# A change to a kernel

A Trainium2 kernel in raw Bass. Each change is traced through the code before it is run; then its result is given, and at the end why.

## The inputs

The reference program's inputs, by name, type and shape:

~~~text
x: float32 [1, 4096, 512]
ctx_1024: float32 [1, 3202, 512]
L0_xattn_W_q: float32 [512, 128]
L0_xattn_W_k: float32 [512, 128]
L0_xattn_W_v: float32 [512, 128]
L0_xattn_W_o: float32 [128, 512]
L0_xattn_w1: float32 [512, 512]
L0_xattn_b1: float32 [512]
L0_xattn_w2: float32 [512, 512]
L0_xattn_b2: float32 [512]
L1_xattn_Wq: float32 [512, 512]
L1_xattn_Wkv: float32 [1024, 512]
L1_xattn_Wo: float32 [512, 512]
L1_xattn_bo: float32 [512]
L1_xattn_ln_q_g: float32 [512]
L1_xattn_ln_q_b: float32 [512]
L1_xattn_ln_kv_g: float32 [512]
L1_xattn_ln_kv_b: float32 [512]
L1_xattn_W1: float32 [2048, 512]
L1_xattn_b1: float32 [2048]
L1_xattn_W2: float32 [512, 2048]
L1_xattn_b2: float32 [512]
~~~

## The kernel

This version passes the check below. Parts that the changes do not touch are left out, as marked.

~~~python
from contextlib import ExitStack, contextmanager
import concourse.bass as bass
from concourse import mybir
F32 = mybir.dt.float32
F32R = mybir.dt.float32r
ALU = mybir.AluOpType
ACT = mybir.ActivationFunctionType
AX = mybir.AxisListType
P = 128
D = 512
KT = D // P
T = 4096
NB = 512
S = 3202
ST = -(-S // P)
SPAD = ST * P
LN_EPS = 1e-5
def f32(ap):
    return ap.bitcast(F32)
@contextmanager
def phase(nc, name):
    with ExitStack() as ctx:
        sems = []
        def sb(n, shape, dt):
            return ctx.enter_context(nc.sbuf_tensor(f"{name}_{n}", shape, dt))
        def ps(n, shape):
            return ctx.enter_context(nc.psum_tensor(f"{name}_{n}", shape, F32))
        def sem(n):
            sems.append(nc.alloc_semaphore(f"{name}_{n}"))
            return sems[-1]
# ... lines 31 to 33 left out
def split_weights(nc, sem, name, jobs):
    PIECE = 2048
# ... lines 36 to 40 left out
    with ExitStack() as inner:
        stage = inner.enter_context(nc.sbuf_tensor(f"{name}_stage", [P, 2, PIECE], F32))
        loaded = [sem(f"w_loaded{i}") for i in range(2)]
        hi_done, lo_done = sem("w_hi_done"), sem("w_lo_done")
        block = inner.enter_context(nc.Block())
        @block.sync
        def _(sp):
            for i, (src, _, _, w) in enumerate(pieces):
                if i >= 2:
                    sp.wait_ge(lo_done, i - 1)
                sp.dma_start(stage[:, i % 2, 0:w], src).then_inc(loaded[i % 2], 16)
        @block.scalar
        def _(act):
            for i, (_, hi, _, w) in enumerate(pieces):
                act.wait_ge(loaded[i % 2], 16 * (i // 2 + 1))
                act.activation(hi, stage[:, i % 2, 0:w], ACT.Copy).then_inc(hi_done, 1)
        @block.vector
        def _(dve):
            for i, (_, hi, lo, w) in enumerate(pieces):
                dve.wait_ge(loaded[i % 2], 16 * (i // 2 + 1))
                dve.wait_ge(hi_done, i + 1)
                dve.tensor_tensor(lo, stage[:, i % 2, 0:w], f32(hi), ALU.subtract).then_inc(lo_done, 1)
def rows(w, width):
    return [w[k * P:(k + 1) * P, 0:width] for k in range(w.shape[0] // P)]
def weight(nc, ctx, name, kt, width):
    hi = ctx.enter_context(nc.sbuf_tensor(f"{name}_hi", [P, kt, width], F32R))
    lo = ctx.enter_context(nc.sbuf_tensor(f"{name}_lo", [P, kt, width], F32R))
    return hi, lo
def weight_jobs(w, dram):
    return [(src, w[0][:, k, :], w[1][:, k, :]) for k, src in enumerate(rows(dram, dram.shape[1]))]
def project(nc, name, x, tokens, weights, outs, ln=None, places=None):
    RING = 4
    full, rest = divmod(tokens, NB)
    rest_pad = -(-rest // P) * P
    BLOCKS = full + (rest > 0)
    LOOPS = (full - 1) // 2
    def products(width):
        found = []
        for src, wname, kind, dst in outs:
            if kind == "heads":
                found += [(src, wname, kind, dst, t) for t in range(width // P)]
            else:
                found += [(src, wname, kind, dst, m) for m in range(weights[wname].shape[1] // P)]
        return found
    STORE = 16 * (P // outs[0][3].shape[3] if outs[0][2] == "items" else 1)
    R = len(products(NB))
    uses = [len(range(s, R, RING)) for s in range(RING)]
    def split_before(n, i):
        kinds = [p[2] for p in products(NB)]
        in_slot = [u for u in range(i % RING, R, RING) if kinds[u] != "heads"]
        return n * len(in_slot) + len([u for u in in_slot if u < i])
    if ln is None:
        XL, NDVE, XH, NACT = 1, 1, 1, 1
        XT_READ = XL
    else:
        XL, XC, SQL, RSTD, XN, Z, ZL = 1, 2, 3, 4, 5, 5 + KT, 6 + KT
        XH, SQ, SQH, STD, ZH = 1, 2, 3, 4, 5
        NDVE, NACT = ZL, ZH
        XT_READ = XC
    with phase(nc, name) as (ctx, sb, ps, sem):
        W = {n: weight(nc, ctx, f"{name}_{n}", KT, w.shape[1]) for n, w in weights.items()}
        split_weights(nc, sem, name, [j for n, w in weights.items() for j in weight_jobs(W[n], w)])
# ... lines 103 to 122 left out
        def width(n):
            return (rest, rest_pad) if isinstance(n, int) and n == full else (NB, NB)
        def blocks(eng):
            with eng.Fori(0, LOOPS) as i:
                yield i * 2, 0, i, True, True
                yield i * 2 + 1, 1, i, True, True
            for n in range(2 * LOOPS, BLOCKS):
                yield n, n % 2, n // 2, n + 1 < BLOCKS, n + 2 < BLOCKS
        def slot(n, i):
            return i % RING, n * uses[i % RING] + i // RING
        def halves(s, kind, dst, wp):
            return out[s][:, 0:wp], out[s][:, NB:NB + wp], prod[s][:, 0:wp]
        def interleave(n, j, more, stages, do_product):
            todo = list(stages) if more else []
            made = products(width(n)[1])
            for i, p in enumerate(made):
                while todo and todo[0][0] * len(made) <= i:
                    todo.pop(0)[1](n + 1, 1 - j)
                do_product(n, j, i, *p)
            for _, f in todo:
                f(n + 1, 1 - j)
        block = ctx.enter_context(nc.Block())
        @block.sync
        def _(sp):
            if ln is not None:
                sp.dma_start(gb[:, 0, :], ln[0][:, :]).then_inc(const_loaded, 16)
                sp.dma_start(gb[:, 1, :], ln[1][:, :]).then_inc(const_loaded, 16)
            def load(n, j):
                w = width(n)[0]
                sp.dma_start(xt[j][:, :, 0:w],
                             x.rearrange("(k p) t -> p k t", p=P)[:, :, bass.ds(n * NB, w)]).then_inc(x_loaded[j], 16)
            def store(n, j, i, src, wn, kind, dst, m):
                s, before = slot(n, i)
                wp = width(n)[1]
                sp.wait_ge(lo_done[s], before + 1)
                if kind == "rows":
                    pairs = [(dst[:, m * P:(m + 1) * P, bass.ds(n * NB, wp)].rearrange("s p c -> p s c"), slice(0, P))]
                elif kind == "items":
                    hd = dst.shape[3]
                    pairs = [(dst[m * P // hd + g, bass.ds(n, 1)].rearrange("o s r c -> r (o s) c"),
                              slice(g * hd, (g + 1) * hd)) for g in range(P // hd)]
                else:
                    H, hd = dst.shape[0], dst.shape[3]
                    to = dst[:, :, bass.ds(n * (NB // P) + m, 1), :].rearrange("h p t d -> p h (t d)")
                    sp.dma_start(to, f32(out[s][:, 0:H * hd]).rearrange("p (h d) -> p h d", h=H)).then_inc(stored[s], 16)
                    return
                of = f32(out[s][:, 0:2 * NB]).rearrange("p (s c) -> p s c", s=2)
                for to, at in pairs:
                    sp.dma_start(to, of[at, :, 0:wp]).then_inc(stored[s], 16)
            load(0, 0)
            load(1, 1)
            for n, j, _, more, two in blocks(sp):
                if two:
                    sp.wait_ge(dve_steps, n * NDVE + XT_READ)
                    load(n + 2, j)
                for i, p in enumerate(products(width(n)[1])):
                    store(n, j, i, *p)
            tail = len(products(rest_pad)) if rest else 0
            for s in range(RING):
                count = full * uses[s] + len(range(s, tail, RING))
                if count:
                    sp.wait_ge(stored[s], STORE * count)
        @block.scalar
        def _(act):
            def split(n, j):
                w = width(n)[0]
                act.wait_ge(x_loaded[j], (n + 2 - j) * 8)
                if not isinstance(n, int) or n > 1:
                    act.wait_ge(prod_done[(R - 1) % RING], (n - 1) * uses[(R - 1) % RING])
                act.activation(raw[j][0][:, :, 0:w], xt[j][:, :, 0:w], ACT.Copy).then_inc(act_steps, 1)
            def squares(n, j):
                w = width(n)[0]
                act.wait_ge(dve_steps, n * NDVE + XC)
                act.activation(sq[:, :, 0:w], xc[:, :, 0:w], ACT.Square).then_inc(act_steps, 1)
                act.wait_ge(act_steps, n * NACT + SQ)
                act.activation(sqh[:, :, 0:w], sq[:, :, 0:w], ACT.Copy).then_inc(act_steps, 1)
            def deviation(n, j):
                w = width(n)[0]
                act.wait_ge(stats_done, n * 2 + 2)
                act.activation(std[:, 0:w], var[:, 0:w], ACT.Sqrt, bias=eps[:, 0:1]).then_inc(act_steps, 1)
            def split_normed(n, j):
                w = width(n)[0]
                act.wait_ge(dve_steps, n * NDVE + Z)
                act.activation(normed[j][0][:, :, 0:w], xc[:, :, 0:w], ACT.Copy).then_inc(act_steps, 1)
            def evacuate(n, j, i, src, wn, kind, dst, m):
                s, before = slot(n, i)
                act.wait_ge(prod_done[s], before + 1)
                act.wait_ge(stored[s], before * STORE)
                if kind == "heads":
                    w = dst.shape[0] * dst.shape[3]
                    act.activation(f32(out[s][:, 0:w]), prod[s][:, 0:w], ACT.Copy).then_inc(lo_done[s], 1)
                    return
                hi, _, y = halves(s, kind, dst, width(n)[1])
                act.activation(hi, y, ACT.Copy).then_inc(hi_done[s], 1)
            stages = [(0, split)]
            if ln is not None:
                act.wait_ge(consts_done, 3)
                stages += list(zip(places["act"], (squares, deviation, split_normed)))
            for _, f in stages:
                f(0, 0)
            for n, j, _, more, _ in blocks(act):
                interleave(n, j, more, stages, evacuate)
        @block.vector
        def _(dve):
            def step(n, k, ins, wait=True):
                ins.then_inc(dve_steps, 1)
                if wait:
                    dve.wait_ge(dve_steps, n * NDVE + k)
            def split(n, j):
                w, wp = width(n)
                if wp > w:
                    dve.wait_ge(prod_done[(R - 1) % RING], (n - 1) * uses[(R - 1) % RING])
                    for t in raw[j] + (normed[j] if ln is not None else ()):
                        dve.memset(f32(t[:, :, w:wp]), 0.0)
                dve.wait_ge(act_steps, n * NACT + XH)
                step(n, XL, dve.tensor_tensor(raw[j][1][:, :, 0:w], xt[j][:, :, 0:w], f32(raw[j][0][:, :, 0:w]),
                                              ALU.subtract), False)
            def centre(n, j):
                w = width(n)[0]
                dve.wait_ge(stats_done, n * 2 + 1)
                step(n, XC, dve.tensor_tensor(xc[:, :, 0:w], xt[j][:, :, 0:w],
                                              mean[:, 0:w].unsqueeze(1).to_broadcast([P, KT, w]), ALU.subtract), False)
            def split_squares(n, j):
                w = width(n)[0]
                dve.wait_ge(act_steps, n * NACT + SQH)
                step(n, SQL, dve.tensor_tensor(sql[:, :, 0:w], sq[:, :, 0:w], f32(sqh[:, :, 0:w]), ALU.subtract), False)
            def norm(n, j):
                w = width(n)[0]
                dve.wait_ge(act_steps, n * NACT + STD)
                step(n, RSTD, dve.reciprocal(rstd[:, 0:w], std[:, 0:w]))
                step(n, XN, dve.tensor_tensor(sq[:, :, 0:w], xc[:, :, 0:w],
                                              rstd[:, 0:w].unsqueeze(1).to_broadcast([P, KT, w]), ALU.mult))
                for k in range(KT):
                    step(n, XN + k + 1, dve.tensor_scalar(xc[:, k, 0:w], sq[:, k, 0:w], gb[:, 0, k:k + 1],
                                                          gb[:, 1, k:k + 1], ALU.mult, ALU.add), False)
            def split_normed(n, j):
                w = width(n)[0]
                dve.wait_ge(act_steps, n * NACT + ZH)
                step(n, ZL, dve.tensor_tensor(normed[j][1][:, :, 0:w], xc[:, :, 0:w], f32(normed[j][0][:, :, 0:w]),
                                              ALU.subtract), False)
            def evacuate(n, j, i, src, wn, kind, dst, m):
                if kind == "heads":
                    return
                s, _ = slot(n, i)
                hi, lo, y = halves(s, kind, dst, width(n)[1])
                dve.wait_ge(hi_done[s], split_before(n, i) + 1)
                dve.tensor_tensor(lo, y, f32(hi), ALU.subtract).then_inc(lo_done[s], 1)
            stages = [(0, split)]
            if ln is not None:
                dve.memset(eps[:], LN_EPS).then_inc(consts_done, 1)
                dve.memset(inv_d[:], 1.0 / D).then_inc(consts_done, 1)
                dve.wait_ge(consts_done, 2)
                dve.tensor_copy(inv_dr[:], inv_d[:]).then_inc(consts_done, 1)
                dve.wait_ge(const_loaded, 32)
                stages += list(zip(places["dve"], (centre, split_squares, norm, split_normed)))
            for _, f in stages:
                f(0, 0)
            for n, j, _, more, _ in blocks(dve):
                interleave(n, j, more, stages, evacuate)
        @block.tensor
        def _(pe):
            def statistic(stat, parts, n, w):
                for i in range(2 * KT):
                    mm = pe.matmul(stat[:, 0:w], inv_dr[:], parts[i // KT][:, i % KT, 0:w],
                                   start=(i == 0), stop=(i == 2 * KT - 1))
                mm.then_inc(stats_done, 1)
            def find_mean(n, j):
                pe.wait_ge(dve_steps, n * NDVE + XL)
                statistic(mean, raw[j], n, width(n)[0])
            def find_variance(n, j):
                pe.wait_ge(dve_steps, n * NDVE + SQL)
                statistic(var, (sqh, sql), n, width(n)[0])
            def product(n, j, i, src, wn, kind, dst, m):
                s, before = slot(n, i)
                wp = width(n)[1]
                if i == 0:
                    pe.wait_ge(dve_steps, n * NDVE + NDVE)
                pe.wait_ge(lo_done[s], before)
                xs, ws = (raw if src == "raw" else normed)[j], W[wn]
                terms = [(k, a, b) for k in range(KT) for a, b in ((0, 0), (0, 1), (1, 0))]
                for t, (k, a, b) in enumerate(terms):
                    if kind == "heads":
                        c = ws[a].shape[2]
                        o, l, r = prod[s][:, 0:c], xs[b][:, k, m * P:(m + 1) * P], ws[a][:, k, :]
                    else:
                        o, l, r = prod[s][:, 0:wp], ws[a][:, k, m * P:(m + 1) * P], xs[b][:, k, 0:wp]
                    mm = pe.matmul(o, l, r, start=(t == 0), stop=(t == len(terms) - 1))
                mm.then_inc(prod_done[s], 1)
            stages = []
            if ln is not None:
                pe.wait_ge(consts_done, 3)
                stages = list(zip(places["pe"], (find_mean, find_variance)))
            for _, f in stages:
                f(0, 0)
            for n, j, _, more, _ in blocks(pe):
                interleave(n, j, more, stages, product)
GROUPS = ST // 2
SCORES = [([0, 1, 2] * ST)[:ST], ([0, 2, 1] * ST)[:ST]]
CHUNKS = 4
UNITS = (NB // P) * CHUNKS
QB = T // NB
class Layout:
    def __init__(self, hd):
        self.hd = hd
        self.data = 3 * hd
        self.C = self.data + 1
        if hd <= 16:
            self.ROWS, self.SIDE, self.SUMS = 64, 4, 4
            self.slots = [[(c, t) for c, t in enumerate(range(4 * i, min(4 * i + 4, ST)))] for i in range(-(-ST // 4))]
            self.batches = [[i] for i in range(len(self.slots))]
            self.at = {0: (5, True), 2: (6, True), 4: (0, False), 6: (1, False), 8: (2, False), 10: (3, False),
                       12: (4, False)}
            self.copy_at = 3
            self.units_at = (0, 2, 3, 5, 6, 8, 10, 11, 13, 15, 16, 18, 19, 21, 23, 24)
            self.early = 8
        else:
            self.ROWS, self.SIDE, self.SUMS = 128, 3, 1
            self.slots = [[(0, 3 * i), (1, 3 * i + 1), (2, 3 * i + 2), (3, ("one", 3 * i))] for i in range(8)]
            self.slots.append([(0, 24), (1, 25), (3, ("sum", None))])
            self.batches = [[0, 1], [2, 3], [4, 5], [6, 7], [8]]
            self.at = {1: (3, True), 3: (4, True), 5: (0, False), 8: (1, False), 11: (2, False)}
            self.copy_at = 4
            self.units_at = (0, 2, 3, 4, 6, 7, 8, 10, 11, 12, 15, 17, 18, 21, 23, 24)
            self.early = 6
        self.HALVES = P // self.ROWS
        self.COLS = SPAD // self.HALVES
        self.NBATCH = len(self.batches)
        tiles = [[t for i in b for _, t in self.slots[i] if not isinstance(t, tuple)] for b in self.batches]
        self.opens = {min(ts): b for b, ts in enumerate(tiles)}
        self.closes = [max(ts) for ts in tiles]
    def key_tile(self, t):
        return t % self.HALVES, t // self.HALVES
    def chunk(self, c):
        if self.HALVES == 1:
            wide = -(-S // (2 * CHUNKS)) * 2
            lo, hi = c * wide, min((c + 1) * wide, S)
            return [(0, at, min(NB, hi - at), at - lo) for at in range(lo, hi, NB)]
        a = self.COLS // CHUNKS
        rest = S - self.COLS
        b = -(-rest // (2 * CHUNKS)) * 2
        return [(0, c * a, a, NB - a), (1, c * b, min(b, rest - c * b), NB)]
class Item:
    def __init__(self, pair, k, qb, j, half, starts=False, next_k=None, next2_k=None, first=False, last=False,
                 final_head=False, last_two=False):
        self.final_head, self.last_two = final_head, last_two
        self.pair, self.k, self.qb, self.j = pair, k, qb, j
        self.h = pair * 2 + k
        self.n = self.h * QB + qb
        self.use = self.h * (QB // 2) + half
        self.prev_use = self.use if j == 1 else self.use - 1
        self.next_use = self.use if j == 0 else self.use + 1
        self.prev_k = 1 - k if starts else k
        self.next_k = k if next_k is None else next_k
        self.next2_k = k if next2_k is None else next2_k
        self.starts_head, self.opens_next = starts, next2_k is not None and next_k is None
        self.first, self.last = first, last
ADDS = 10
def attention(nc, name, H, hd, q, k, v, row, acc_out, sums_out):
    SCALE = float(hd) ** -0.5
    L = Layout(hd)
    ROWS, HALVES, C, ROW = L.ROWS, L.HALVES, L.C, L.data
    SIDE, SUMS, NBATCH = L.SIDE, L.SUMS, L.NBATCH
    APART = SUMS == 1
    PAIRS = H // 2
    LAST_KEYS = S - (ST - 1) * P
    EARLY = L.early
    ACC_ROWS = P if not APART else 3 * 32 + 1
    with phase(nc, name) as (ctx, sb, ps, sem):
        kt = [sb(f"k{i}", [P, L.COLS], F32R) for i in range(2)]
        vt = [sb(f"v{i}", [P, ST, 32], F32) for i in range(2)]
        qt = [sb(f"q{i}", [P, NB], F32R) for i in range(2)]
        qm = [sb(f"qm{i}", [P, NB], F32R) for i in range(2)]
        prob = sb("prob", [P, ST, NB], F32)
        acc_sb = [sb(f"acc_sb{i}", [P, NB], F32) for i in range(2)]
        maxes = [sb(f"maxes{i}", [P, NB // P, CHUNKS], F32) for i in range(2)]
        negmax = [sb(f"negmax{i}", [P, NB // P], F32R) for i in range(2)]
        if APART:
            ones = sb("ones", [P, 1], F32)
            added, total = sb("added", [P, 2, NB], F32), sb("total", [P, NB], F32)
        score = [ps(f"score{i}", [P, NB]) for i in range(3)]
        mscore = [ps(f"mscore{i}", [P, 2 * NB]) for i in range(2)]
        acc = ps("acc", [P, NB])
        k_loaded = [sem(f"k_loaded{i}") for i in range(2)]
        v_loaded = [sem(f"v_loaded{i}") for i in range(2)]
        q_loaded = [sem(f"q_loaded{i}") for i in range(2)]
        qm_loaded = [sem(f"qm_loaded{i}") for i in range(2)]
        row_stored = [sem(f"row_stored{i}") for i in range(2)]
        row_loaded = [sem(f"row_loaded{i}") for i in range(2)]
        filled = sem("filled")
        score_done, exp_done, pv_done = sem("score_done"), sem("exp_done"), sem("pv_done")
        unit_done, unit_read, neg_done = sem("unit_done"), sem("unit_read"), sem("neg_done")
        add_done, acc_copied = sem("add_done"), sem("acc_copied")
        acc_stored = [sem(f"acc_stored{i}") for i in range(2)]
        LOADS = 16 * 3 * HALVES
        STORED = 16 * (SIDE + SUMS)
        def items(eng):
            def pair(p, first, last):
                for kk in range(2):
                    final = last and kk == 1
                    yield Item(p, kk, 0, 0, 0, starts=True, first=first and kk == 0, final_head=final)
                    with eng.Fori(0, QB // 2 - 2) as i:
                        yield Item(p, kk, i * 2 + 1, 1, i)
                        yield Item(p, kk, i * 2 + 2, 0, i + 1)
                    yield Item(p, kk, QB - 3, 1, QB // 2 - 2)
                    yield Item(p, kk, QB - 2, 0, QB // 2 - 1, next2_k=1 - kk, last_two=final)
                    yield Item(p, kk, QB - 1, 1, QB // 2 - 1, next_k=1 - kk, next2_k=1 - kk, last=final, last_two=final)
            yield from pair(0, True, False)
            with eng.Fori(1, PAIRS - 1) as p:
                yield from pair(p, False, False)
            yield from pair(PAIRS - 1, False, True)
        def score_free(it, t):
            b = SCORES[it.j][t]
            same = [u for u in range(t) if SCORES[it.j][u] == b]
            if same:
                return it.n * ST + same[-1] + 1
            if it.first:
                return None
            return it.n * ST + max(u for u in range(ST) if SCORES[1 - it.j][u] == b) + 1 - ST
        def units_of(it, half_step):
            if half_step not in L.units_at:
                return None
            u = L.units_at.index(half_step) + EARLY
            if u < UNITS:
                return None if it.last else (1, u)
            return None if it.last_two else (2, u - UNITS)
        FILLS, REFILLS, TOP = [], [], []
        for i in range(2):
            FILLS.append((vt[i][:], 0.0))
            for half in range(HALVES):
                at = half * ROWS + ROW // 32 * 32
                valid = min(L.COLS, S - half * L.COLS)
                FILLS.append((f32(kt[i][at:at + 32, 0:valid]), 1.0))
                if valid < L.COLS:
                    FILLS.append((f32(kt[i][at:at + 32, valid:L.COLS]), 0.0))
            if not APART:
                REFILLS.append((vt[i][:, 0:ST - 1, hd:hd + 1], 1.0))
                TOP.append((vt[i][0:LAST_KEYS, ST - 1, hd:hd + 1], 1.0))
        if APART:
            FILLS.append((ones[:], 1.0))
        NFILL = len(FILLS) + len(REFILLS) + len(TOP)
        q_items = q.rearrange("h b s r c -> (h b) s r c")
        block = ctx.enter_context(nc.Block())
        @block.sync
        def _(sp):
            def load_kv(h, kk):
                rows = bass.ds(h * hd, hd)
                for half in range(HALVES):
                    for i, part in enumerate((0, 1, 0)):
                        at = half * ROWS + i * hd
                        sp.dma_start(f32(kt[kk][at:at + hd, :]),
                                     k[part, rows, half * L.COLS:(half + 1) * L.COLS]).then_inc(k_loaded[kk], 16)
                sp.dma_start(vt[kk][:, :, 0:hd],
                             v[bass.ds(h, 1)].rearrange("o p t d -> p (o t) d")).then_inc(v_loaded[kk], 16)
            def load_q(tile, n, loaded):
                for half in range(HALVES):
                    for i, part in enumerate((0, 0, 1)):
                        at = half * ROWS + i * hd
                        sp.dma_start(f32(tile[at:at + hd, :]),
                                     q_items[bass.ds(n, 1), part].rearrange("o r c -> (o r) c")).then_inc(loaded, 16)
            def move_row(n, j, use):
                sp.wait_ge(neg_done, n + 1)
                sp.dma_start(row[j, :].rearrange("(p t) -> p t", p=P), f32(negmax[j][:])).then_inc(row_stored[j], 16)
                sp.wait_ge(row_stored[j], use * 16 + 16)
                for half in range(HALVES):
                    at = half * ROWS + ROW
                    sp.dma_start(f32(qt[j][at:at + 1, :]), row[j:j + 1, :]).then_inc(row_loaded[j], 16)
            def store(h, qb, j, n):
                sp.wait_ge(acc_copied, n + 1)
                cols = bass.ds(qb * NB, NB)
                for i in range(SIDE):
                    sp.dma_start(acc_out[i, bass.ds(h * hd, hd), cols],
                                 acc_sb[j][i * 32:i * 32 + hd, :]).then_inc(acc_stored[j], 16)
                for i in range(SUMS):
                    at = 3 * 32 if APART else i * 32 + hd
                    sp.dma_start(sums_out[i, bass.ds(h, 1), cols],
                                 acc_sb[j][at:at + 1, :]).then_inc(acc_stored[j], 16)
            sp.wait_ge(filled, NFILL)
            load_q(qm[0], 0, qm_loaded[0])
            load_kv(0, 0)
            load_q(qm[1], 1, qm_loaded[1])
            load_q(qt[0], 0, q_loaded[0])
            load_kv(1, 1)
            move_row(0, 0, 0)
            for it in items(sp):
                if not it.last:
                    if not it.first:
                        sp.wait_ge(score_done, it.n * ST)
                    load_q(qt[1 - it.j], it.n + 1, q_loaded[1 - it.j])
                if not it.last_two:
                    sp.wait_ge(neg_done, it.n + 1)
                    load_q(qm[it.j], it.n + 2, qm_loaded[it.j])
                if not it.first:
                    if it.starts_head:
                        store(it.h - 1, QB - 1, 1 - it.j, it.n - 1)
                    else:
                        store(it.h, it.qb - 1, 1 - it.j, it.n - 1)
                if it.starts_head and not it.first and not it.final_head:
                    load_kv(it.h + 1, 1 - it.k)
                if not it.last:
                    move_row(it.n + 1, 1 - it.j, it.next_use)
                if it.last:
                    store(it.h, it.qb, it.j, it.n)
            for j in range(2):
                sp.wait_ge(acc_stored[j], H * (QB // 2) * STORED)
        @block.gpsimd
        def _(pool):
            for it in items(pool) if APART else ():
                base = it.n * ADDS
                for i in range(1, 8):
                    pool.wait_ge(exp_done, it.n * ST + 3 * i + 3)
                    if i == 1:
                        if not it.first:
                            pool.wait_ge(add_done, base)
                        pool.tensor_tensor(added[:], prob[:, 1:3], prob[:, 4:6], ALU.add).then_inc(add_done, 1)
                    else:
                        pool.wait_ge(add_done, base + i - 1)
                        pool.tensor_tensor(added[:], added[:], prob[:, 3 * i + 1:3 * i + 3],
                                           ALU.add).then_inc(add_done, 1)
                pool.wait_ge(exp_done, it.n * ST + ST)
                pool.wait_ge(add_done, base + 7)
                pool.tensor_tensor(added[:, 0], added[:, 0], prob[:, 24], ALU.add).then_inc(add_done, 1)
                pool.tensor_tensor(added[0:LAST_KEYS, 1], added[0:LAST_KEYS, 1], prob[0:LAST_KEYS, 25],
                                   ALU.add).then_inc(add_done, 1)
                pool.wait_ge(add_done, base + 9)
                if not it.first:
                    pool.wait_ge(pv_done, it.n * NBATCH)
                pool.tensor_tensor(total[:], added[:, 0], added[:, 1], ALU.add).then_inc(add_done, 1)
        @block.scalar
        def _(act):
            def copy_acc(n, j, use):
                act.wait_ge(pv_done, n * NBATCH + NBATCH)
                act.wait_ge(acc_stored[j], use * STORED)
                act.activation(acc_sb[j][0:ACC_ROWS, :], acc[0:ACC_ROWS, :], ACT.Copy).then_inc(acc_copied, 1)
            def exp(it, t):
                act.wait_ge(score_done, it.n * ST + t + 1)
                if t in L.opens and not it.first:
                    b = L.opens[t]
                    act.wait_ge(pv_done, it.n * NBATCH - NBATCH + b + 1)
                    if APART:
                        act.wait_ge(add_done, it.n * ADDS - ADDS + 2 * b + 1)
                act.activation(prob[:, t], score[SCORES[it.j][t]][:], ACT.Exp, scale=SCALE).then_inc(exp_done, 1)
            for it in items(act):
                for s in range(GROUPS):
                    if s == L.copy_at and not it.first:
                        copy_acc(it.n - 1, 1 - it.j, it.prev_use)
                    exp(it, 2 * s)
                    exp(it, 2 * s + 1)
                if it.last:
                    copy_acc(it.n, it.j, it.use)
        @block.vector
        def _(dve):
            def maximum(n, j, use, u):
                t, c = divmod(u, CHUNKS)
                pieces = L.chunk(c)
                lo, hi = pieces[0][3], pieces[-1][3] + pieces[-1][2]
                dve.wait_ge(unit_done, n * UNITS + u + 1)
                dve.tensor_reduce(maxes[j][:, t, c:c + 1], mscore[u % 2][:, lo:hi], AX.X, ALU.max).then_inc(unit_read, 1)
                if u == UNITS - 1:
                    dve.wait_ge(unit_read, n * UNITS + UNITS)
                    if not (isinstance(n, int) and n < 2):
                        dve.wait_ge(row_stored[j], use * 16)
                    dve.tensor_reduce(negmax[j][:], maxes[j][:], AX.X, ALU.max, negate=True).then_inc(neg_done, 1)
            for ap, value in FILLS:
                dve.memset(ap, value).then_inc(filled, 1)
            dve.wait_ge(filled, len(FILLS))
            for ap, value in REFILLS:
                dve.memset(ap, value).then_inc(filled, 1)
            dve.wait_ge(filled, len(FILLS) + len(REFILLS))
            for ap, value in TOP:
                dve.memset(ap, value).then_inc(filled, 1)
            for u in range(UNITS):
                maximum(0, 0, 0, u)
            for u in range(EARLY):
                maximum(1, 1, 0, u)
            for it in items(dve):
                for half_step in range(ST):
                    if x := units_of(it, half_step):
                        ahead, u = x
                        if ahead == 1:
                            maximum(it.n + 1, 1 - it.j, it.next_use, u)
                        else:
                            maximum(it.n + 2, it.j, it.use + 1, u)
        @block.tensor
        def _(pe):
            def unit(n, j, kk, u):
                t, c = divmod(u, CHUNKS)
                if not (isinstance(n, int) and n == 0 and u < 2):
                    pe.wait_ge(unit_read, n * UNITS + u - 1)
                for half, at, wide, to in L.chunk(c):
                    r = half * ROWS
                    mm = pe.matmul(mscore[u % 2][:, to:to + wide], qm[j][r:r + ROW, t:NB:NB // P],
                                   kt[kk][r:r + ROW, at:at + wide], start=True, stop=True)
                mm.then_inc(unit_done, 1)
            def scores(it, t):
                free = score_free(it, t)
                if free is not None:
                    pe.wait_ge(exp_done, free)
                half, i = L.key_tile(t)
                r = half * ROWS
                pe.matmul(score[SCORES[it.j][t]][:], kt[it.k][r:r + C, i * P:(i + 1) * P], qt[it.j][r:r + C, :],
                          start=True, stop=True).then_inc(score_done, 1)
            def weigh(n, kk, b):
                if b == 0:
                    pe.wait_ge(acc_copied, n)
                pe.wait_ge(exp_done, n * ST + L.closes[b] + 1)
                for i in L.batches[b]:
                    for c, what in L.slots[i]:
                        after = [x for later in L.slots[i + 1:] for x, _ in later if x == c]
                        if isinstance(what, tuple):
                            if what[0] == "sum":
                                pe.wait_ge(add_done, n * ADDS + ADDS)
                            mm = pe.matmul(acc[c * 32:c * 32 + 1, :], ones[:],
                                           total[:] if what[0] == "sum" else prob[:, what[1]],
                                           start=(i == 0), stop=not after)
                            continue
                        half, at = L.key_tile(what)
                        mm = pe.matmul(acc[c * 32:c * 32 + 32, :], vt[kk][:, half * (ST // HALVES) + at, :],
                                       prob[:, what], start=(i == 0), stop=not after)
                mm.then_inc(pv_done, 1)
            pe.wait_ge(qm_loaded[0], LOADS)
            pe.wait_ge(k_loaded[0], LOADS)
            for u in range(UNITS):
                unit(0, 0, 0, u)
            pe.wait_ge(qm_loaded[1], LOADS)
            for u in range(EARLY):
                unit(1, 1, 0, u)
            def due(it, half_step):
                if not (x := units_of(it, half_step)):
                    return
                ahead, u = x
                if ahead == 1:
                    unit(it.n + 1, 1 - it.j, it.next_k, u)
                    return
                if u == 0:
                    pe.wait_ge(qm_loaded[it.j], (it.use + 2) * LOADS)
                    if it.opens_next:
                        pe.wait_ge(k_loaded[it.next2_k], (it.pair + it.k + 1) * LOADS)
                unit(it.n + 2, it.j, it.next2_k, u)
            for it in items(pe):
                for s in range(GROUPS):
                    if s == 0:
# ... lines 664 to 668 left out
                    due(it, 2 * s + 1)
                    if s in L.at:
                        b, last = L.at[s]
                        if last and not it.first:
                            weigh(it.n - 1, it.prev_k, b)
                        elif not last:
# ... lines 675 to 677 left out
                if it.last:
                    for b, last in L.at.values():
                        if last:
                            weigh(it.n, it.k, b)
def blocks_of(eng):
    B = T // NB
    with eng.Fori(0, B // 2 - 1) as i:
        yield i * 2, 0, i, True, True
        yield i * 2 + 1, 1, i, True, True
    yield B - 2, 0, B // 2 - 1, True, False
    yield B - 1, 1, B // 2 - 1, False, False
TERMS = ((0, 0), (0, 1), (1, 0))
def feature_tiles(ap, n):
    return ap.rearrange("(k p) t -> p k t", p=P)[:, :, bass.ds(n * NB, NB)]
def output_projection(nc, name, acc, sums, recips, x, wo, bo, out):
    KO = wo.shape[0] // P
    H = sums.shape[1]
    hd = wo.shape[0] // H
    HT = P // hd
    SIDE, SUMS = acc.shape[0], sums.shape[0]
    LOAD = 16 * (SIDE + H)
    spread = [t.rearrange("h (c t) -> (h c) t", c=P // H) for t in [sums[i] for i in range(SUMS)] + [recips]]
    with phase(nc, name) as (ctx, sb, ps, sem):
        WO = weight(nc, ctx, f"{name}_wo", KO, D)
        split_weights(nc, sem, name, weight_jobs(WO, wo))
        biaso = sb("biaso", [P, KT], F32)
        part = [sb(f"part{i}", [P, SIDE + 1, KO, NB], F32) for i in range(2)]
        total = sb("total", [P, SUMS, H * T // P], F32)
        oh = [sb(f"oh{i}", [P, KO, NB], F32R) for i in range(2)]
        ol = [sb(f"ol{i}", [P, KO, NB], F32R) for i in range(2)]
# ... lines 708 to 715 left out
        sum_done, o_done, hi_done, lo_done = sem("sum_done"), sem("o_done"), sem("hi_done"), sem("lo_done")
        prod_done, added = sem("prod_done"), [sem(f"added{i}") for i in range(2)]
        block = ctx.enter_context(nc.Block())
        @block.sync
        def _(sp):
            if bo is not None:
                sp.dma_start(biaso[:], bo[:, :]).then_inc(const_loaded, 16)
            def load_acc(n, j):
                for i in range(SIDE):
                    sp.dma_start(part[j][:, i], feature_tiles(acc[i], n)).then_inc(acc_loaded[j], 16)
            def load_recips(n, j):
                for h in range(H):
                    at = h % HT * hd
                    sp.dma_start(part[j][at:at + hd, SIDE, h // HT, :],
                                 recips[h:h + 1, bass.ds(n * NB, NB)].broadcast_to([hd, NB])).then_inc(acc_loaded[j], 16)
            def load_x(n, j):
                sp.dma_start(xin[j][:], feature_tiles(x, n)).then_inc(x_loaded[j], 16)
            for i in range(SUMS):
                sp.dma_start(total[:, i], spread[i]).then_inc(sums_loaded, 16)
            for j in range(2):
                load_acc(j, j)
                load_x(j, j)
            sp.wait_ge(recip_done, 1)
            sp.dma_start(spread[SUMS], total[:, 0]).then_inc(recips_stored, 16)
            sp.wait_ge(recips_stored, 16)
            for j in range(2):
                load_recips(j, j)
            for n, j, i, more, two in blocks_of(sp):
                if two:
                    sp.wait_ge(lo_done, n + 1)
                    load_acc(n + 2, j)
                    load_recips(n + 2, j)
                sp.wait_ge(added[j], (i + 1) * KT)
                if two:
                    load_x(n + 2, j)
                sp.dma_start(feature_tiles(out, n), xout[j][:]).then_inc(stored[j], 16)
            for j in range(2):
                sp.wait_ge(stored[j], T // NB // 2 * 16)
        @block.vector
        def _(dve):
            def normalise(n, j, i):
                dve.wait_ge(acc_loaded[j], i * LOAD + LOAD)
                for s in range(1, SIDE):
                    dve.tensor_tensor(part[j][:, 0], part[j][:, 0], part[j][:, s], ALU.add).then_inc(sum_done, 1)
                    dve.wait_ge(sum_done, n * (SIDE - 1) + s)
                dve.tensor_tensor(part[j][:, 0], part[j][:, 0], part[j][:, SIDE], ALU.mult).then_inc(o_done, 1)
            def split(n, j):
                dve.wait_ge(hi_done, n + 1)
                dve.tensor_tensor(ol[j][:], part[j][:, 0], f32(oh[j][:]), ALU.subtract).then_inc(lo_done, 1)
            def add(n, j, i):
                dve.wait_ge(prod_done, n + 1)
                dve.wait_ge(x_loaded[j], i * 16 + 16)
                dve.wait_ge(stored[j], i * 16)
                for m in range(KT):
                    if bo is not None:
                        dve.scalar_tensor_tensor(xout[j][:, m], prod[j][m][:], biaso[:, m:m + 1], xin[j][:, m],
                                                 ALU.add, ALU.add).then_inc(added[j], 1)
                    else:
                        dve.tensor_tensor(xout[j][:, m], prod[j][m][:], xin[j][:, m], ALU.add).then_inc(added[j], 1)
            if bo is not None:
                dve.wait_ge(const_loaded, 16)
            dve.wait_ge(sums_loaded, 16 * SUMS)
            for i in range(1, SUMS):
                dve.tensor_tensor(total[:, 0], total[:, 0], total[:, i], ALU.add).then_inc(total_done, 1)
                dve.wait_ge(total_done, i)
            dve.reciprocal(total[:, 0], total[:, 0]).then_inc(recip_done, 1)
            normalise(0, 0, 0)
            split(0, 0)
            for n, j, i, more, _ in blocks_of(dve):
                if more:
                    normalise(n + 1, 1 - j, i + j)
                    split(n + 1, 1 - j)
                add(n, j, i)
        @block.scalar
        def _(act):
            def split(n, j):
                act.wait_ge(o_done, n + 1)
                act.activation(oh[j][:], part[j][:, 0], ACT.Copy).then_inc(hi_done, 1)
            split(0, 0)
            for n, j, _, more, _ in blocks_of(act):
                if more:
                    act.wait_ge(prod_done, n)
                    split(n + 1, 1 - j)
        @block.tensor
        def _(pe):
            for n, j, i, _, _ in blocks_of(pe):
                pe.wait_ge(lo_done, n + 1)
                pe.wait_ge(added[j], i * KT)
                for d in range(KT):
                    for t, (k, a, c) in enumerate([(k, a, c) for k in range(KO) for a, c in TERMS]):
                        mm = pe.matmul(prod[j][d][:], WO[a][:, k, d * P:(d + 1) * P], (oh, ol)[c][j][:, k],
                                       start=(t == 0), stop=(t == 3 * KO - 1))
                mm.then_inc(prod_done, 1)
def feed_forward(nc, name, x, w1, b1, func, w2, b2, out):
    F = w1.shape[1]
    FT = F // P
    HALF = FT // 2
    with phase(nc, name) as (ctx, sb, ps, sem):
# ... lines 814 to 816 left out
        X = [sb(f"X{i}", [P, KT, NB], F32) for i in range(2)]
# ... lines 818 to 833 left out
        y_done, stored = sem("y_done"), sem("stored")
        block = ctx.enter_context(nc.Block())
        def hidden(n, j, more):
            return [(n, j, m) for m in range(1, FT)] + ([(n + 1, 1 - j, 0)] if more else [])
        def uses(n, m):
            return m % 2, n * HALF + m // 2
        SPLIT_AT = {m: [] for m in range(1, FT)}
# ... lines 841 to 843 left out
        def _(sp):
            sp.dma_start(bias1[:], b1[:, :]).then_inc(const_loaded, 16)
            sp.dma_start(bias2[:], b2[:, :]).then_inc(const_loaded, 16)
            for j in range(2):
                sp.dma_start(X[j][:], feature_tiles(x, j)).then_inc(x_loaded[j], 16)
            for n, j, _, _, two in blocks_of(sp):
                sp.wait_ge(y_done, (n + 1) * KT)
                if two:
                    sp.dma_start(X[j][:], feature_tiles(x, n + 2)).then_inc(x_loaded[j], 16)
                sp.dma_start(feature_tiles(out, n), y[:]).then_inc(stored, 16)
            sp.wait_ge(stored, T // NB * 16)
        @block.scalar
        def _(act):
            def split(j, i, k):
                if k == 0:
                    act.wait_ge(x_loaded[j], i * 16 + 16)
                act.activation(xh[j][:, k], X[j][:, k], ACT.Copy).then_inc(xh_done, 1)
            def tile(n, m):
                b, before = uses(n, m)
                act.wait_ge(hp_done[b], before + 1)
                act.wait_ge(hl_done[b], before)
                act.activation(h[b][:], hp[b][:], func, bias=bias1[:, m:m + 1]).then_inc(h_done[b], 1)
                act.wait_ge(h_done[b], before + 1)
                act.wait_ge(used[b], before)
                act.activation(hh[b][:], h[b][:], ACT.Copy).then_inc(hh_done[b], 1)
            act.wait_ge(const_loaded, 32)
            for k in range(KT):
                split(0, 0, k)
            tile(0, 0)
            for n, j, i, more, _ in blocks_of(act):
                for nn, _, m in hidden(n, j, more):
                    for k in SPLIT_AT.get(m, ()) if more else ():
                        split(1 - j, i + j, k)
                    tile(nn, m)
        @block.vector
        def _(dve):
            def split(n, j, k):
                dve.wait_ge(xh_done, n * KT + k + 1)
                dve.tensor_tensor(xl[j][:, k], X[j][:, k], f32(xh[j][:, k]), ALU.subtract).then_inc(xl_done, 1)
            def tile(n, m):
                b, before = uses(n, m)
                dve.wait_ge(hh_done[b], before + 1)
                dve.tensor_tensor(hl[b][:], h[b][:], f32(hh[b][:]), ALU.subtract).then_inc(hl_done[b], 1)
            dve.wait_ge(const_loaded, 32)
            for k in range(KT):
                split(0, 0, k)
            tile(0, 0)
            for n, j, _, more, _ in blocks_of(dve):
                for nn, _, m in hidden(n, j, more):
                    for k in SPLIT_AT.get(m, ()) if more else ():
                        split(n + 1, 1 - j, k)
                    tile(nn, m)
                dve.wait_ge(used[(FT - 1) % 2], n * HALF + HALF)
                dve.wait_ge(stored, n * 16)
                for m in range(KT):
                    dve.scalar_tensor_tensor(y[:, m], yp[m][:], bias2[:, m:m + 1], X[j][:, m],
                                             ALU.add, ALU.add).then_inc(y_done, 1)
        @block.tensor
        def _(pe):
            def hidden_tile(n, j, m):
                b, before = uses(n, m)
                if m == 0:
                    pe.wait_ge(xl_done, (n + 1) * KT)
                pe.wait_ge(h_done[b], before)
                for t, (k, a, c) in enumerate([(k, a, c) for k in range(KT) for a, c in TERMS]):
                    mm = pe.matmul(hp[b][:], W1[a][:, k, m * P:(m + 1) * P], (xh, xl)[c][j][:, k],
                                   start=(t == 0), stop=(t == 3 * KT - 1))
                mm.then_inc(hp_done[b], 1)
            def use_hidden(n, m):
                b, before = uses(n, m)
                pe.wait_ge(hl_done[b], before + 1)
                if m == 0:
                    pe.wait_ge(y_done, n * KT)
                for a, c in TERMS:
                    for d in range(KT):
                        mm = pe.matmul(yp[d][:], W2[a][:, m, d * P:(d + 1) * P], (hh, hl)[c][b][:],
                                       start=(m == 0 and (a, c) == (0, 0)), stop=(m == FT - 1 and (a, c) == (1, 0)))
                mm.then_inc(used[b], 1)
            hidden_tile(0, 0, 0)
            for n, j, _, more, _ in blocks_of(pe):
                for nn, jj, m in hidden(n, j, more):
                    hidden_tile(nn, jj, m)
                    use_hidden(n, m - 1 if m else FT - 1)
                if not more:
                    use_hidden(n, FT - 1)
def build(nc, a, out):
    L0, L1 = (8, 16), (16, 32)
    def scratch(n, shape):
        return nc.dram_tensor(n, shape, F32).ap()
    q, k, v, acc, sums, recips = [], [], [], [], [], []
    for i, (H, hd) in enumerate((L0, L1)):
# ... lines 935 to 959 left out
TRANSPOSED = {"x", "ctx_1024", "L0_xattn_w1", "L0_xattn_w2", "L1_xattn_Wq", "L1_xattn_Wkv", "L1_xattn_Wo",
              "L1_xattn_W1", "L1_xattn_W2"}
def kernel(**inputs):
# ... lines 963 to 967 left out
    for name, value in inputs.items():
# ... lines 969 to 977 left out
        aps[name] = nc.dram_tensor(f"in_{name}", a.shape, mybir.dt.from_np(a.dtype), kind="ExternalInput").ap()
    out = nc.dram_tensor("out_t", (D, T), F32, kind="ExternalOutput").ap()
# ... lines 980 to 983 left out
~~~

## The check

Each version is built for the chip and then run in the instruction-level simulator with its race detector on. The run must end, and the outputs must be finite and agree with the reference within bounds. A version can fail by a data race, a semaphore race, a deadlock, NaN or inf, wrong values, a read of memory that it has not written, or a refusal by the build. The simulator fills memory that was never written with NaN and refuses most reads of bytes that still belong to an earlier tile.

## Change 1, to the kernel above

~~~diff
--- before.py
+++ after.py
@@ -336,12 +336,13 @@
             self.units_at = (0, 2, 3, 5, 6, 8, 10, 11, 13, 15, 16, 18, 19, 21, 23, 24)
             self.early = 8
         else:
-            self.ROWS, self.SIDE, self.SUMS = 128, 3, 1
-            self.slots = [[(0, 3 * i), (1, 3 * i + 1), (2, 3 * i + 2), (3, ("one", 3 * i))] for i in range(8)]
-            self.slots.append([(0, 24), (1, 25), (3, ("sum", None))])
-            self.batches = [[0, 1], [2, 3], [4, 5], [6, 7], [8]]
-            self.at = {1: (3, True), 3: (4, True), 5: (0, False), 8: (1, False), 11: (2, False)}
-            self.copy_at = 4
+            self.ROWS, self.SIDE, self.SUMS = 128, 2, 2
+            self.slots = [[(0, 2 * i), (1, 2 * i + 1), (2, ("one", 2 * i)), (3, ("one", 2 * i + 1))]
+                          for i in range(13)]
+            self.batches = [[0, 1], [2, 3], [4, 5], [6, 7], [8, 9], [10, 11], [12]]
+            self.at = {0: (5, True), 1: (6, True), 4: (0, False), 6: (1, False), 8: (2, False), 10: (3, False),
+                       12: (4, False)}
+            self.copy_at = 2
             self.units_at = (0, 2, 3, 4, 6, 7, 8, 10, 11, 12, 15, 17, 18, 21, 23, 24)
             self.early = 6
         self.HALVES = P // self.ROWS
@@ -376,13 +377,12 @@
         self.next2_k = k if next2_k is None else next2_k
         self.starts_head, self.opens_next = starts, next2_k is not None and next_k is None
         self.first, self.last = first, last
-ADDS = 10
 def attention(nc, name, H, hd, q, k, v, row, acc_out, sums_out):
     SCALE = float(hd) ** -0.5
     L = Layout(hd)
     ROWS, HALVES, C, ROW = L.ROWS, L.HALVES, L.C, L.data
     SIDE, SUMS, NBATCH = L.SIDE, L.SUMS, L.NBATCH
-    APART = SUMS == 1
+    APART = SUMS == 2
     PAIRS = H // 2
     LAST_KEYS = S - (ST - 1) * P
     EARLY = L.early
@@ -398,7 +398,6 @@
         negmax = [sb(f"negmax{i}", [P, NB // P], F32R) for i in range(2)]
         if APART:
             ones = sb("ones", [P, 1], F32)
-            added, total = sb("added", [P, 2, NB], F32), sb("total", [P, NB], F32)
         score = [ps(f"score{i}", [P, NB]) for i in range(3)]
         mscore = [ps(f"mscore{i}", [P, 2 * NB]) for i in range(2)]
         acc = ps("acc", [P, NB])
@@ -411,7 +410,7 @@
         filled = sem("filled")
         score_done, exp_done, pv_done = sem("score_done"), sem("exp_done"), sem("pv_done")
         unit_done, unit_read, neg_done = sem("unit_done"), sem("unit_read"), sem("neg_done")
-        add_done, acc_copied = sem("add_done"), sem("acc_copied")
+        acc_copied = sem("acc_copied")
         acc_stored = [sem(f"acc_stored{i}") for i in range(2)]
         LOADS = 16 * 3 * HALVES
         STORED = 16 * (SIDE + SUMS)
@@ -493,7 +492,7 @@
                     sp.dma_start(acc_out[i, bass.ds(h * hd, hd), cols],
                                  acc_sb[j][i * 32:i * 32 + hd, :]).then_inc(acc_stored[j], 16)
                 for i in range(SUMS):
-                    at = 3 * 32 if APART else i * 32 + hd
+                    at = (2 + i) * 32 if APART else i * 32 + hd
                     sp.dma_start(sums_out[i, bass.ds(h, 1), cols],
                                  acc_sb[j][at:at + 1, :]).then_inc(acc_stored[j], 16)
             sp.wait_ge(filled, NFILL)
@@ -524,29 +523,6 @@
                     store(it.h, it.qb, it.j, it.n)
             for j in range(2):
                 sp.wait_ge(acc_stored[j], H * (QB // 2) * STORED)
-        @block.gpsimd
-        def _(pool):
-            for it in items(pool) if APART else ():
-                base = it.n * ADDS
-                for i in range(1, 8):
-                    pool.wait_ge(exp_done, it.n * ST + 3 * i + 3)
-                    if i == 1:
-                        if not it.first:
-                            pool.wait_ge(add_done, base)
-                        pool.tensor_tensor(added[:], prob[:, 1:3], prob[:, 4:6], ALU.add).then_inc(add_done, 1)
-                    else:
-                        pool.wait_ge(add_done, base + i - 1)
-                        pool.tensor_tensor(added[:], added[:], prob[:, 3 * i + 1:3 * i + 3],
-                                           ALU.add).then_inc(add_done, 1)
-                pool.wait_ge(exp_done, it.n * ST + ST)
-                pool.wait_ge(add_done, base + 7)
-                pool.tensor_tensor(added[:, 0], added[:, 0], prob[:, 24], ALU.add).then_inc(add_done, 1)
-                pool.tensor_tensor(added[0:LAST_KEYS, 1], added[0:LAST_KEYS, 1], prob[0:LAST_KEYS, 25],
-                                   ALU.add).then_inc(add_done, 1)
-                pool.wait_ge(add_done, base + 9)
-                if not it.first:
-                    pool.wait_ge(pv_done, it.n * NBATCH)
-                pool.tensor_tensor(total[:], added[:, 0], added[:, 1], ALU.add).then_inc(add_done, 1)
         @block.scalar
         def _(act):
             def copy_acc(n, j, use):
@@ -558,8 +534,6 @@
                 if t in L.opens and not it.first:
                     b = L.opens[t]
                     act.wait_ge(pv_done, it.n * NBATCH - NBATCH + b + 1)
-                    if APART:
-                        act.wait_ge(add_done, it.n * ADDS - ADDS + 2 * b + 1)
                 act.activation(prob[:, t], score[SCORES[it.j][t]][:], ACT.Exp, scale=SCALE).then_inc(exp_done, 1)
             for it in items(act):
                 for s in range(GROUPS):
@@ -629,10 +603,8 @@
                     for c, what in L.slots[i]:
                         after = [x for later in L.slots[i + 1:] for x, _ in later if x == c]
                         if isinstance(what, tuple):
-                            if what[0] == "sum":
-                                pe.wait_ge(add_done, n * ADDS + ADDS)
-                            mm = pe.matmul(acc[c * 32:c * 32 + 1, :], ones[:],
-                                           total[:] if what[0] == "sum" else prob[:, what[1]],
+                            keys = P if what[1] < ST - 1 else LAST_KEYS
+                            mm = pe.matmul(acc[c * 32:c * 32 + 1, :], ones[0:keys, :], prob[0:keys, what[1]],
                                            start=(i == 0), stop=not after)
                             continue
                         half, at = L.key_tile(what)
~~~

### Trace

1. The hunks in order, for the `hd > 16` layout, which is L1 with H = 16, hd = 32.
- Layout: `SIDE, SUMS` go from 3, 1 to 2, 2. There are 13 slots over `acc` column groups 0 to 3, 7 batches, a new `at`, and `copy_at` 2.
- `ADDS` goes; `APART` becomes `SUMS == 2`.
- Buffers `added` and `total` and semaphore `add_done` go.
- `store`: the sum rows become `(2 + i) * 32`.
- The gpsimd block goes.
- `exp` loses its `add_done` wait.
- `weigh`: the ones-matmul reads `ones[0:keys]` and `prob[0:keys, what[1]]`.

2. Which layouts are APART? ST = ceil(3202/128) = 26, GROUPS = 13, LAST_KEYS = 3202 - 3200 = 2. For hd = 16, SUMS = 4, so `APART` stays False and the reduced path is untouched. For hd = 32, SUMS = 2 gives True. No other layout exists.

3. Slots and batches. Slot i holds tiles 2i and 2i+1 in groups 0 and 1, with their ones-products in groups 2 and 3. i = 0 gives tiles 0, 1; i = 6 gives 12, 13; i = 12 gives 24, 25. Tuples are filtered from `tiles`, so `closes` = [3, 7, 11, 15, 19, 23, 25] and `opens` = {0:0, 4:1, 8:2, 12:3, 16:4, 20:5, 24:6}. `at` lists batches 0 to 4 as own-item and 5, 6 as carried over, so all seven run once, in order 5, 6 (previous), then 0 to 4. NBATCH = 7 agrees with seven `pv_done` increments per item.

4. Accumulation. `start=(i == 0)` holds for each of the four groups in slot 0. Could one group's start clear another? The Trainium skill's PSUM page says the clear covers the bank over the 32-partition quadrants written; the groups start at 0, 32, 64, 96, one quadrant each. `stop=not after` is true only at i = 12, since every slot holds all four c. Groups are independent.

5. Operands of the new matmul. `ones` is [128, 1], `prob[0:keys, t]` is [keys, 512], both F32; the output is one row, 512 fp32, one bank. For t = 0..24, keys = 128; for t = 25, keys = 2, so padding probabilities are excluded, as the removed `added[0:LAST_KEYS, 1]` line did. Starts are partitions 0 for the inputs and 64 or 96 for the output. A two-row contraction is a smaller row tile; could it collide with the full-row matmuls in the same bank? The preceding product into quadrant 2 uses rows 0..127, including the same starting row group, and the last product into quadrant 3 is in program order after it. PE writes land in issue order. The Trainium skill's collision warning concerns different row tiles running concurrently, and here the row groups overlap rather than being disjoint. A small doubt remains, not a finding.

6. Sum value: group 2 sums even tiles 0..24, group 3 odd tiles 1..25. `store` sends rows 64 and 96 to `sums_out[0]` and `[1]`. `output_projection` adds `total[:, i]` for i in 1..SUMS-1, here one addition, then takes the reciprocal. The denominator is complete.

7. What guarded `prob` before? Two waits: `pv_done` for PE and `add_done` for the pool. The pool no longer reads `prob`. For item n, exp of t = 20 waits `pv_done` at n*7 - 7 + 6, which is batch 5 of n-1; it contains slots 10, 11, so tiles 20..23 in both product and ones form. The increment is on the last matmul of the batch, and matmuls complete in program order. Tile 24 waits on batch 6 alike. No overwrite precedes a read.

8. Is there a cycle at `copy_at` = 2? On ScalarE: exp 0, 1, exp 2, 3, then `copy_acc(n-1)`, waiting `pv_done` >= n*7. On PE: batch 5 of n-1 comes in s = 0, batch 6 in s = 1, waiting `exp_done` n*26, met when the previous item's exps end. At s = 2, tile 4 takes bank 1 (j = 0), freed by exp of tile 1, and tile 5 takes bank 2, freed by exp of tile 2; both exps precede the copy. At s = 4 batch 0 waits `acc_copied` >= n, posted by the copy before exp 4. First item: `it.first` skips the carried batches and the copy. Last: `at.values()` issues 5, 6, then ScalarE copies. The exact lines 664 to 668 and 675 to 677 are left out. The printed waits form no loop.

9. SP side: `STORED` = 16*(2+2) = 64, formerly 16*(3+1) = 64; `store` issues 2 + 2 DMAs on `acc_stored[j]`. Counts match the final wait `H * (QB // 2) * STORED`. `load_kv` still follows `store` with `acc_copied`, so the old V has been consumed, batch 6 included.

10. `ones` is memset in FILLS; SP waits `filled` >= NFILL before its loads, and PE waits `k_loaded`. The first read is ordered. Removed names: `add_done`, `added` and `total` have no remaining reader in `attention`; the "sum" branch is gone.

11. `copy_acc` reads `acc[0:ACC_ROWS]`, with ACC_ROWS = 97. Formerly group 2 wrote rows 64..95; now it writes row 64 only. Are rows 65..95 unwritten? Within this phase, yes. The phase's PSUM is 3 + 2*2 + 1 = 8 banks, the same allocation as in the hd = 16 attention, where `acc[c*32:c*32+32]` writes all 128 rows with a 32-wide V. `output_projection` also fills [P, NB] products. If L0 runs first (the loop enumerates L0, L1; lines 935 to 959 are left out), those rows hold finite leftovers. The copies land in `acc_sb` rows 65..95, and `store` sends only rows 0..63, 64 and 96. The leftovers reach no output. A simulator that charged a raw tensor for an earlier one's bytes would object; this is the main residual risk.

12. Downstream shapes: `output_projection` takes SIDE from `acc.shape[0]` and SUMS from `sums.shape[0]`. With SIDE = 2, `sum_done` needs n*1 + 1; `LOAD` follows SIDE. The scratch shapes are in left-out lines; the two layers already differ in SIDE and SUMS, and nothing printed shows a fixed 3 and 1. SBUF shrinks in attention by three 2 KiB columns; `total` of the projection grows by 2 KiB while `part` loses 16 KiB per partition.

13. Weighing: counts, order, stores and sums close. The riskiest access is the copy of `acc` rows 65..95. For outputs it closes on `acc_sb[j][i * 32:i * 32 + hd, :]` and `acc_sb[j][at:at + 1, :]`; for finiteness it rests on earlier phases having filled the bank. If it fails, a refused or NaN read there is the likeliest form. The forecast is that the version will pass.

Verdict before the run: it passes the check (chance of passing: 66 in 100).

### Result

The version read memory that it had not written, or went out of bounds.

~~~text
RuntimeError: Attempt to read data for psum tensor a1_acc (id: 42) accessed memory that's potentially conflicting with
  - o0_prod13 (line 27, 
~~~

## Trying a fix

Step 11 found it, as its main residual risk: `a1_acc` rows 65..95, read by `acc[0:ACC_ROWS, :]`, have no write in this phase and still belong to `o0_prod13`. The message is cut after "line 27,". Widening the ones-products fills those rows and keeps every count.

~~~diff
--- before.py
+++ after.py
@@ -398,5 +398,5 @@
         negmax = [sb(f"negmax{i}", [P, NB // P], F32R) for i in range(2)]
         if APART:
-            ones = sb("ones", [P, 1], F32)
+            ones = sb("ones", [P, 32], F32)
         score = [ps(f"score{i}", [P, NB]) for i in range(3)]
         mscore = [ps(f"mscore{i}", [P, 2 * NB]) for i in range(2)]
@@ -605,5 +605,5 @@
                         if isinstance(what, tuple):
                             keys = P if what[1] < ST - 1 else LAST_KEYS
-                            mm = pe.matmul(acc[c * 32:c * 32 + 1, :], ones[0:keys, :], prob[0:keys, what[1]],
+                            mm = pe.matmul(acc[c * 32:c * 32 + 32, :], ones[0:keys, :], prob[0:keys, what[1]],
                                            start=(i == 0), stop=not after)
                             continue
~~~

Groups 2 and 3 now write rows 64..95 and 96..127, each of them a copy of its sum, so all 97 copied rows are written first. Rows 64 and 96 keep their values and no semaphore count moves. `ones` grows by 124 bytes per partition, where `added` and `total` freed 6 KiB. The remaining risk is a later fault behind the first copy, in the left-out scratch shapes or in later waits. Chance of passing: 88 in 100.

The patched version passed the check.

The run confirms that filling rows 65 to 95 cures the refused read and hid no second fault under this check; no chip run was made. Both hunks are needed together. No wait is added and no part of the change given up; PE only writes 31 further copies of each sum row. Another place is `copy_acc`: copying rows 0 to 64 and row 96 apart, with `acc_copied` counted to match.

## Why change 1 failed

The rule is that the check refuses most reads of bytes still belonging to an earlier tile; it comes from the section on the check. Before the change, V products in group 2 covered rows 64 to 95, and the single-row group 3 supplied row 96, the last one copied. Only the checker objects: `store` sends `acc_sb` rows 0 to 63, 64 and 96, so the stale rows reach no output.

The trace in hindsight. Step 11 found the place and weighed it wrongly. It counted rows 65 to 95 as unwritten, then reasoned from "finite leftovers" and from the rows that `store` sends. Neither matters where the check refuses the read itself. Comparing `ACC_ROWS` = 97 with the rows that the four groups write decides the case before any run. Step 11 named an objecting simulator only as a residual risk, though the rule was stated.

Step 13 kept that weighing: it closed the access for outputs on `acc_sb[j][at:at + 1, :]` and forecast a pass, although it named a refused read as the likeliest failure. Step 5's doubt, the two-row contraction with `LAST_KEYS`, was not a fault under this check: the patched version keeps `keys = P if what[1] < ST - 1 else LAST_KEYS`.

To carry over. When a change narrows what is written in an on-chip tensor, compare the bytes written in that phase with the full range that each later instruction reads; under this check most reads of bytes that still belong to an earlier tile fail, even if nothing later uses them.
